# A change to a kernel

A Trainium2 kernel in raw Bass. Each change is traced through the code before it is run; then its result is given, and at the end why.

## The inputs

From the reference program:

~~~python
kernel_name = 'mk_gnn_resnorm_d1_gnn_r32_069fb0'
_drawn_inputs = setup_inputs
def setup_inputs(seed: int=0):
    np.random.seed(seed)
    _w = jnp.asarray
    def _rec_inputs():
        import jax
        import jax.numpy as jnp
        _gk = jax.random.key(seed)
        x = -0.0003713 + 1 * jax.random.normal(jax.random.fold_in(_gk, 1), (3125, 128), jnp.float32)
        src = jax.random.randint(jax.random.fold_in(_gk, 2), (50000,), 0, 3125, jnp.int32)
        dst = jnp.minimum((3125 * jax.random.uniform(jax.random.fold_in(_gk, 3), (50000,)) ** 2.0).astype(jnp.int32), 99999)
        _o = jnp.argsort(dst, stable=True)
        src = src[_o]
        dst = dst[_o]
        edge_type_16 = jax.random.randint(jax.random.fold_in(_gk, 12), (50000,), 0, 16, jnp.int32)
        return (x, src, dst, edge_type_16)
    x, src, dst, edge_type_16 = _rec_inputs()
    def _L0_gnn_setup():
        import jax, jax.numpy as jnp
        import numpy as np
        N_NODES = 3125
        N_EDGES = 18750
        D_IN = 128
        D_OUT = 128
        N_REL = 16
        N_BASES = 8
        key = jax.random.key(seed)
        ks = jax.random.split(key, 6)
        x = jax.random.normal(ks[0], (N_NODES, D_IN), dtype=jnp.float32)
        edge_index = jax.random.randint(ks[1], (2, N_EDGES), 0, N_NODES, dtype=jnp.int64)
        edge_type = jax.random.randint(ks[2], (N_EDGES,), 0, N_REL, dtype=jnp.int64)
        b_lim = float(np.sqrt(6.0 / (D_IN + D_OUT)))
        c_lim = float(np.sqrt(6.0 / (N_REL + N_BASES)))
        w_lim = float(np.sqrt(6.0 / (D_IN + D_OUT)))
        bases = jax.random.uniform(ks[3], (N_BASES, D_IN, D_OUT), jnp.float32, -b_lim, b_lim)
        coefficients = jax.random.uniform(ks[4], (N_REL, N_BASES), jnp.float32, -c_lim, c_lim)
        w_self = jax.random.uniform(ks[5], (D_OUT, D_IN), jnp.float32, -w_lim, w_lim)
        return {'x': x, 'edge_index': edge_index, 'edge_type': edge_type, 'bases': bases, 'coefficients': coefficients, 'w_self': w_self}
    _L0_gnn_all = _L0_gnn_setup()
    _L0_gnn_in = {k: v for k, v in _L0_gnn_all.items() if k in ('bases', 'coefficients', 'w_self')}
    del _L0_gnn_all
    return {'x': x, 'src': src, 'dst': dst, 'edge_type_16': edge_type_16, 'L0_gnn_bases': _L0_gnn_in['bases'], 'L0_gnn_coefficients': _L0_gnn_in['coefficients'], 'L0_gnn_w_self': _L0_gnn_in['w_self']}
def setup_inputs(seed=0):
    import zlib
    import numpy as np
    out = dict(_drawn_inputs(seed))
    spreads = {}
    factors = {}
    for name, (base, spread) in spreads.items():
        noise = np.random.default_rng([zlib.crc32(name.encode()), seed]).standard_normal(out[name].shape)
        drawn = base * np.exp(spread * noise) if base else spread * noise
        out[name] = jnp.asarray(drawn.astype(out[name].dtype))
    for name, factor in factors.items():
        out[name] = (out[name] * factor).astype(out[name].dtype)
    return out
~~~

## The kernel

This version passes the check below.

~~~python
from contextlib import ExitStack
import concourse.bass as bass
from concourse import mybir
F32 = mybir.dt.float32
F16 = mybir.dt.float16
BF16 = mybir.dt.bfloat16
I32 = mybir.dt.int32
ALU = mybir.AluOpType
ACT = mybir.ActivationFunctionType
AX_X = mybir.AxisListType.X
P = 128
NODES = 3125
D = 128
TYPES = 16
BASES = 8
EDGES = 50000
EPS = 1e-5
NB = -(-NODES // P)
NFULL = NODES // P
NLAST = NODES - NFULL * P
BLOCK = 256
BLOCKS = -(-NODES // BLOCK)
EP = 125
EJ = EDGES // EP
TILES = (EDGES + BLOCKS * (P - 1)) // P
TP = TILES + TILES % 2
BANK = 512
YCOLS = TYPES * D
YC = YCOLS // BANK
SHIFT = NODES * TYPES * BLOCK // 2
DIGIT = 4096
RY = 4
RP = 16
EARLY = 9
PLACED = (NB - EARLY) * RP
SU = 8
SCATTER_ROUNDS = (EJ - PLACED) // (2 * SU)
GU = 8
RG = 2 * GU
IC = P // BASES
IH = D // IC
def rgcn(nc, x, src, dst, etype, bases, coefs, w_self, out):
    ctx = ExitStack()
    with ctx:
        def sb(name, shape, dt):
            return ctx.enter_context(nc.sbuf_tensor(name, shape, dt))
        def sem(name):
            return ctx.enter_context(nc.semaphore(name))
        weights = nc.dram_tensor("weights", (TYPES, D, D), F32).ap()
        table = nc.dram_tensor("table", (NODES * TYPES, D), F32).ap()
        slots = nc.dram_tensor("slots", (P * TP, 1), F32).ap()
        x_sb = sb("x_sb", [P, NB, D], F32)
        xT = sb("xT", [P, NB, P], F32)
        bases_sb = sb("bases_sb", [P, IH, D], F32)
        coef_bc = sb("coef_bc", [P, TYPES, BASES], F32)
        own_i = sb("own_i", [P, BASES], I32)
        own_s = sb("own_s", [P, BASES], I32)
        own = sb("own", [P, BASES], F32)
        same_i = sb("same_i", [P, IC], I32)
        same_m = sb("same_m", [P, IC], I32)
        same = sb("same", [P, IC], F32)
        coef_own = sb("coef_own", [P, TYPES, BASES], F32)
        coef_col = sb("coef_col", [P, TYPES], F32)
        mix = sb("mix", [P, TYPES, IC], F32)
        xcur = sb("xcur", [P, 2, P], F32)
        wself = sb("wself", [P, D], F32)
        wselfT = sb("wselfT", [P, D], F32)
        W = sb("W", [P, TYPES, D], F32)
        ytile = sb("ytile", [P, RY, YCOLS], F32)
        wmix = ytile[:, RY - 1, :].rearrange("p (a c) -> p a c", a=2)
        diag = sb("diag", [P, P], F32)
        ident = sb("ident", [P, P], F32)
        before = sb("before", [P, P], F32)
        ones = sb("ones", [P, P], F32)
        ones_row = sb("ones_row", [P, EJ], F32)
        zeros = sb("zeros", [P, TP], F32)
        iota_slot = sb("iota_slot", [P, P], F16)
        iota_tile = sb("iota_tile", [P, TP], F16)
        iota_row = sb("iota_row", [P, BLOCK], F32)
        iota_t1 = sb("iota_t1", [1, TP], F32)
        src_i = sb("src_i", [EP, EJ], I32)
        dst_i = sb("dst_i", [EP, EJ], I32)
        type_i = sb("type_i", [EP, EJ], I32)
        blk_i = sb("blk_i", [EP, EJ], I32)
        blk_h = sb("blk_h", [EP, EJ], BF16)
        row_i = sb("row_i", [EP, EJ], I32)
        inblk = sb("inblk", [EP, BLOCKS, EJ], BF16)
        rank_all = sb("rank", [P, BLOCKS, EJ], F32)
        rank = rank_all[0:EP, :, :]
        offs = sb("offs", [EP, BLOCKS], F32)
        need_i = sb("need_i", [P, BLOCKS], I32)
        need_t = sb("need_t", [P, BLOCKS], I32)
        need_f = sb("need_f", [P, BLOCKS], F32)
        ends = sb("ends", [P, BLOCKS], F32)
        starts = sb("starts", [P, BLOCKS], F32)
        pos_f = sb("pos_f", [EP, EJ], F32)
        pos_i = sb("pos_i", [EP, EJ], I32)
        tile_i = sb("tile_i", [EP, EJ], I32)
        slot_i = sb("slot_i", [EP, EJ], I32)
        tile_f = sb("tile_f", [EP, EJ], F32)
        slot_f = sb("slot_f", [EP, EJ], F32)
        addr_i = sb("addr_i", [EP, EJ], I32)
        word0 = sb("word0", [EP, EJ], F32)
        word1 = sb("word1", [EP, EJ], F32)
        word = sb("word", [EP, EJ], F32)
        wdig_i = sb("wdig_i", [EP, EJ], I32)
        hi_i = sb("hi_i", [EP, EJ], I32)
        lo_i = sb("lo_i", [EP, EJ], I32)
        hi_f = sb("hi_f", [EP, EJ], F32)
        lo_f = sb("lo_f", [EP, EJ], F32)
        tblk_a = sb("tblk_a", [1, TP], F32)
        tblk_b = sb("tblk_b", [1, TP], F32)
        tblk_i = sb("tblk_i", [1, TP], I32)
        ends_i = sb("ends_i", [1, BLOCKS], I32)
        dst_w = sb("dst_w", [EP, EJ], F32)
        type_w = sb("type_w", [EP, EJ], F32)
        row_w = sb("row_w", [EP, EJ], F32)
        word_pos = sb("word_pos", [EP, EJ], F32)
        zeros_h = sb("zeros_h", [P, TP], F16)
        oneslot = sb("oneslot", [EP, RP, P], F16)
        slotoh = sb("slotoh", [EP, RP, 2, P], F16)
        tileoh = sb("tileoh", [EP, RP, TP], F16)
        sD = sb("sD", [P, TP], F32)
        sw0 = sb("sw0", [P, TP], F32)
        sw = sb("sw", [P, TP], F32)
        sneg = sb("sneg", [P, TP], F32)
        sval = sb("sval", [P, TP], I32)
        sidx = sb("sidx", [P, TP], I32)
        srow_i = sb("srow_i", [P, TP], I32)
        sempty = sb("sempty", [P, TP], F32)
        srow = sb("srow", [P, TP], F32)
        gath = sb("gath", [P, 2, GU, D], F32)
        idx_ring = sb("idx_ring", [P, 2, GU], I32)
        addr_ring = sb("addr_ring", [EP, 2, SU], I32)
        word_ring = sb("word_ring", [EP, 2, SU], F32)
        rowoh = rank_all[:, :, :].rearrange("p k j -> p (k j)")[:, 0:RG * BLOCK].rearrange("p (t r) -> p t r", t=RG)
        in_ytile = ytile[:, :, :].rearrange("p s c -> p (s c)")
        h = in_ytile[:, 0:NB * D].rearrange("p (q f) -> p q f", q=NB)
        normal = in_ytile[:, NB * D:2 * NB * D].rearrange("p (q f) -> p q f", q=NB)
        sq = sb("sq", [P, 4, D], F32)
        hsum = sb("hsum", [P, NB], F32)
        hneg = sb("hneg", [P, NB], F32)
        hvar = sb("hvar", [P, NB], F32)
        hstd = sb("hstd", [P, NB], F32)
        hinv = sb("hinv", [P, NB], F32)
        eps_c = sb("eps_c", [P, 1], F32)
        ps = ctx.enter_context(nc.psum_tensor("ps", [P, 8, BANK], F32))
        acc = ps[:, 0:7, :].rearrange("p b c -> p (b c)")
        ps_hi, ps_lo = ps[:, 4, 0:TP], ps[:, 5, 0:TP]
        ps_before, ps_total = ps[0:EP, 7, 0:BLOCKS], ps[:, 7, BLOCKS:2 * BLOCKS]
        x_loaded = sem("x_loaded")
        bases_loaded = sem("bases_loaded")
        coef_loaded = sem("coef_loaded")
        wself_loaded = sem("wself_loaded")
        src_loaded = sem("src_loaded")
        dst_loaded = sem("dst_loaded")
        consts = sem("consts")
        dve_step = sem("dve_step")
        zero_ready = sem("zero_ready")
        slots_zeroed = sem("slots_zeroed")
        masks = sem("masks")
        xT_made = sem("xT_made")
        xT_copied = sem("xT_copied")
        mix_ready = sem("mix_ready")
        wmix_made = sem("wmix_made")
        wmix_copied = sem("wmix_copied")
        w_stored = [sem(f"w_stored{i}") for i in range(2)]
        w_ready = [sem(f"w_ready{i}") for i in range(2)]
        xcur_ready = sem("xcur_ready")
        rows_ready = sem("rows_ready")
        word_step = sem("word_step")
        word_ready = sem("word_ready")
        digits_ready = sem("digits_ready")
        onehots_ready = sem("onehots_ready")
        ends_ready = sem("ends_ready")
        y_made = sem("y_made")
        y_copied = sem("y_copied")
        y_stored = [sem(f"y_stored{i}") for i in range(RY)]
        ranks_ready = sem("ranks_ready")
        prefix_ready = sem("prefix_ready")
        addr_ready = sem("addr_ready")
        scattered = [sem(f"scattered{i}") for i in range(2)]
        addr_copied = sem("addr_copied")
        idx_copied = sem("idx_copied")
        place_ready = sem("place_ready")
        place_used = sem("place_used")
        slots_loaded = sem("slots_loaded")
        tblk_ready = sem("tblk_ready")
        gathered = [sem(f"gathered{i}") for i in range(RG)]
        rowoh_ready = sem("rowoh_ready")
        summed = sem("summed")
        act_step = sem("act_step")
        std_ready = sem("std_ready")
        normed = sem("normed")
        out_stored = sem("out_stored")
        block = ctx.enter_context(nc.Block())
        CONSTS = 7
        def edge_pieces():
            return [(0, 112), (112, 124), (124, EP)]
        @block.sync
        def _(sp):
            def load_edges(tile, a, s):
                v = a.rearrange("(p j) -> p j", p=EP)
                for lo, hi in edge_pieces():
                    sp.dma_start(tile[lo:hi, :], v[lo:hi, :]).then_inc(s, 16)
            load_edges(src_i, src, src_loaded)
            load_edges(dst_i, dst, dst_loaded)
            load_edges(type_i, etype, dst_loaded)
            sp.wait_ge(zero_ready, 1)
            sp.dma_start(slots.rearrange("(p t) o -> p (t o)", p=P), zeros[:, :]).then_inc(slots_zeroed, 16)
            rows = weights.rearrange("r (i h) o -> (r i) (h o)", h=IH)
            for half in range(2):
                sp.wait_ge(wmix_copied, 2 * (half + 1))
                sp.dma_start(rows[half * P:(half + 1) * P, :], wmix[:, half, :]).then_inc(w_stored[half], 16)
            for half in range(2):
                types = slice(half * TYPES // 2, (half + 1) * TYPES // 2)
                sp.wait_ge(w_stored[half], 16)
                sp.dma_start(W[:, types, :], weights[types, :, :].rearrange("r i o -> i r o")).then_inc(w_ready[half], 16)
            rows = table.rearrange("(n t) o -> n (t o)", t=TYPES)
            with sp.Fori(0, NFULL // RY) as g:
                for s in range(RY):
                    q = g * RY + s
                    sp.wait_ge(y_copied, YC * (q + 1))
                    sp.dma_start(rows[bass.ds(q * P, P), :], ytile[:, s, :]).then_inc(y_stored[s], 16)
            sp.wait_ge(y_copied, YC * NB)
            sp.dma_start(rows[NFULL * P:NODES, :], ytile[0:NLAST, NFULL % RY, :]).then_inc(y_stored[NFULL % RY], 16)
            for half in range(2):
                sp.wait_ge(scattered[half], 16 * SU * SCATTER_ROUNDS)
            sp.dma_start(sD[:, :], slots.rearrange("(p t) o -> p (t o)", p=P)).then_inc(slots_loaded, 16)
            rows = out[0:NFULL * P, :].rearrange("(q p) f -> p q f", p=P)
            for part in range(2):
                tiles = slice(part * NFULL // 2, (part + 1) * NFULL // 2)
                sp.wait_ge(normed, part + 1)
                sp.dma_start(rows[:, tiles, :], normal[:, tiles, :]).then_inc(out_stored, 16)
            sp.wait_ge(normed, 3)
            sp.dma_start(out[NFULL * P:NODES, :], normal[0:NLAST, NFULL, :]).then_inc(out_stored, 16)
            sp.wait_ge(out_stored, 48)
        @block.gpsimd
        def _(pool):
            nc.gpsimd.iota(own_i[:, :], [[-IC, BASES]], channel_multiplier=1).then_inc(consts, 1)
            nc.gpsimd.iota(same_i[:, :], [[-1, IC]], channel_multiplier=1).then_inc(consts, 1)
            nc.gpsimd.iota(diag[:, :], [[1, P]], channel_multiplier=-1,
                           allow_small_or_imprecise_dtypes=True).then_inc(consts, 1)
            nc.gpsimd.iota(iota_slot[:, :], [[1, P]], channel_multiplier=0,
                           allow_small_or_imprecise_dtypes=True).then_inc(consts, 1)
            nc.gpsimd.iota(iota_tile[:, :], [[1, TP]], channel_multiplier=0,
                           allow_small_or_imprecise_dtypes=True).then_inc(consts, 1)
            nc.gpsimd.iota(iota_row[:, :], [[1, BLOCK]], channel_multiplier=0,
                           allow_small_or_imprecise_dtypes=True).then_inc(consts, 1)
            nc.gpsimd.iota(iota_t1[:, :], [[1, TP]], channel_multiplier=0,
                           allow_small_or_imprecise_dtypes=True).then_inc(consts, 1)
            words = [0]
            def wstep(ins):
                words[0] += 1
                ins.then_inc(word_step, 1)
                pool.wait_ge(word_step, words[0])
            pool.wait_ge(dst_loaded, 32 * len(edge_pieces()))
            nc.gpsimd.tensor_scalar(dst_w[:, :], dst_i[:, :], float(TYPES * BLOCK), float(-SHIFT), ALU.mult, ALU.add)
            wstep(nc.gpsimd.tensor_scalar(type_w[:, :], type_i[:, :], float(BLOCK), 0.0, ALU.mult, ALU.add))
            wstep(nc.gpsimd.tensor_tensor(word0[:, :], dst_w[:, :], type_w[:, :], ALU.add))
            pool.wait_ge(rows_ready, 1)
            wstep(nc.gpsimd.tensor_copy(row_w[:, :], row_i[:, :]))
            wstep(nc.gpsimd.tensor_tensor(word1[:, :], word0[:, :], row_w[:, :], ALU.add))
            wstep(nc.gpsimd.tensor_scalar(word_pos[:, :], word1[:, :], 0.0, None, ALU.is_ge))
            nc.gpsimd.tensor_tensor(word[:, :], word1[:, :], word_pos[:, :], ALU.add).then_inc(word_ready, 1)
            pool.wait_ge(word_ready, 1)
            pool.wait_ge(slots_zeroed, 16)
            pool.wait_ge(addr_ready, 1)
            def scatter_rounds(g, first):
                for half in range(2):
                    j = (g * 2 + half) * SU + PLACED
                    if not first:
                        pool.wait_ge(scattered[half], g * (16 * SU))
                    nc.gpsimd.tensor_copy(addr_ring[:, half, :], addr_i[:, bass.ds(j, SU)]).then_inc(addr_copied, 1)
                    nc.gpsimd.tensor_copy(word_ring[:, half, :], word[:, bass.ds(j, SU)]).then_inc(addr_copied, 1)
                    pool.wait_ge(addr_copied, g * 4 + 2 * (half + 1))
                    for s in range(SU):
                        nc.gpsimd.indirect_dma_start(
                            out=slots[:, :],
                            out_offset=bass.IndirectOffsetOnAxis(ap=addr_ring[:, half, s:s + 1], axis=0),
                            in_=word_ring[:, half, s:s + 1], in_offset=None).then_inc(scattered[half], 16)
            scatter_rounds(0, True)
            with pool.Fori(1, SCATTER_ROUNDS) as g:
                scatter_rounds(g, False)
            def gather(half, s):
                nc.gpsimd.indirect_dma_start(
                    out=gath[:, half, s, :], out_offset=None, in_=table[:, :],
                    in_offset=bass.IndirectOffsetOnAxis(ap=idx_ring[:, half, s:s + 1], axis=0)
                ).then_inc(gathered[half * GU + s], 16)
            for s in range(RY):
                pool.wait_ge(y_stored[s], 16 * len(range(s, NB, RY)))
            def gather_round(r, half, n):
                pool.wait_ge(idx_copied, r + 1)
                nc.gpsimd.nop(nofuse=True)
                for s in range(n):
                    gather(half, s)
            gather_round(0, 0, GU)
            gather_round(1, 1, GU)
            with pool.Fori(1, TILES // RG) as g:
                for half in range(2):
                    gather_round(g * 2 + half, half, GU)
            gather_round(TILES // RG * 2, 0, TILES % RG)
        @block.scalar
        def _(act):
            act.dma_start(coef_bc[:, :, :].rearrange("p r b -> p (r b)"),
                          coefs.rearrange("r b -> (r b)").partition_broadcast(P)).then_inc(coef_loaded, 16)
            act.dma_start(bases_sb[:, :, :].rearrange("p h o -> p (h o)"),
                          bases.rearrange("b (i h) o -> (b i) (h o)", h=IH)).then_inc(bases_loaded, 16)
            act.dma_start(wself[:, :], w_self[:, :]).then_inc(wself_loaded, 16)
            act.dma_start(x_sb[:, 0:NFULL, :], x[0:NFULL * P, :].rearrange("(q p) f -> p q f", p=P)).then_inc(x_loaded, 16)
            act.wait_ge(zero_ready, 2)
            act.dma_start(x_sb[0:NLAST, NFULL, :], x[NFULL * P:NODES, :]).then_inc(x_loaded, 16)
            for half in range(2):
                for c in range(2):
                    act.wait_ge(wmix_made, 2 * half + c + 1)
                    nc.scalar.copy(wmix[:, half, c * BANK:(c + 1) * BANK], ps[:, 2 * half + c, :]).then_inc(wmix_copied, 1)
            for g in range(-(-NB // 4)):
                n = min(4, NB - 4 * g)
                act.wait_ge(xT_made, g + 1)
                nc.scalar.copy(xT[:, 4 * g:4 * g + n, :].rearrange("p q n -> p (q n)"),
                               ps[:, 6 + g % 2, 0:n * P]).then_inc(xT_copied, 1)
            act.wait_ge(xT_made, -(-NB // 4) + 1)
            nc.scalar.copy(wselfT[:, :], ps[:, 5, 0:P]).then_inc(xT_copied, 1)
            def next_x(q, s):
                nc.scalar.copy(xcur[:, s, :], xT[:, bass.ds(q, 1), :].rearrange("p o n -> p (o n)")).then_inc(xcur_ready, 1)
            def copy_tile(q, s, ahead=True):
                for c in range(YC):
                    act.wait_ge(y_made, YC * q + c + 1)
                    nc.scalar.copy(ytile[:, s, c * BANK:(c + 1) * BANK], ps[:, c, :]).then_inc(y_copied, 1)
                if ahead:
                    next_x(q + 2, s % 2)
            def digits(j, s):
                act.wait_ge(onehots_ready, j + 1)
                nc.scalar.activation(slotoh[:, s, 0, :], oneslot[:, s, :], ACT.Copy, scale=hi_f[:, bass.ds(j, 1)])
                nc.scalar.activation(slotoh[:, s, 1, :], oneslot[:, s, :], ACT.Copy,
                                     scale=lo_f[:, bass.ds(j, 1)]).then_inc(place_ready, 1)
            act.wait_ge(xT_copied, -(-NB // 4) + 1)
            next_x(0, 0)
            next_x(1, 1)
            for q in range(RY):
                copy_tile(q, q)
            for q in range(RY, EARLY):
                act.wait_ge(y_stored[q % RY], 16 * (q // RY))
                copy_tile(q, q % RY)
            act.wait_ge(digits_ready, 1)
            with act.Fori(0, (NB - EARLY) // RY - 1) as g:
                for u in range(RY):
                    q, s = g * RY + EARLY + u, (EARLY + u) % RY
                    act.wait_ge(y_stored[s], g * 16 + 16 * ((EARLY + u) // RY))
                    copy_tile(q, s)
                    for v in range(RP):
                        digits(g * (RY * RP) + u * RP + v, v)
            for q in range(NB - RY, NB):
                act.wait_ge(y_stored[q % RY], 16 * (q // RY))
                copy_tile(q, q % RY, ahead=q + 2 < NB)
                for v in range(RP):
                    digits((q - EARLY) * RP + v, v)
            steps = [0]
            def step(ins):
                steps[0] += 1
                ins.then_inc(act_step, 1)
                act.wait_ge(act_step, steps[0])
            act.wait_ge(ends_ready, 1)
            for y in y_stored:
                act.wait_ge(y, 16 * (NB // RY))
            for b in range(-(-NB // 4)):
                n = min(4, NB - 4 * b)
                if b < BLOCKS // 2:
                    done = act.value_load(ends_i[0:1, 2 * b + 1:2 * b + 2], min_val=1, max_val=TILES)
                    act.wait_ge(summed, done)
                else:
                    act.wait_ge(summed, TILES)
                for q in range(4 * b, 4 * b + n):
                    last = nc.scalar.activation(h[:, q, :], acc[:, q * D:(q + 1) * D], ACT.Copy, accum_out=hsum[:, q:q + 1])
                step(last)
                step(nc.scalar.mul(hneg[:, 4 * b:4 * b + n], hsum[:, 4 * b:4 * b + n], -1.0 / D))
                for q in range(4 * b, 4 * b + n):
                    last = nc.scalar.activation(sq[:, q % 4, :], h[:, q, :], ACT.Square, bias=hneg[:, q:q + 1],
                                                accum_out=hvar[:, q:q + 1])
                step(last)
                nc.scalar.activation(hstd[:, 4 * b:4 * b + n], hvar[:, 4 * b:4 * b + n], ACT.Sqrt, bias=eps_c[:, 0:1],
                                     scale=1.0 / D).then_inc(std_ready, 1)
        @block.vector
        def _(dve):
            steps = [0]
            def step(ins):
                steps[0] += 1
                ins.then_inc(dve_step, 1)
                dve.wait_ge(dve_step, steps[0])
            nc.vector.memset(zeros[:, :], 0.0).then_inc(zero_ready, 1)
            nc.vector.memset(x_sb[:, NFULL, :], 0.0).then_inc(zero_ready, 1)
            nc.vector.memset(zeros_h[:, :], 0.0)
            nc.vector.memset(ones_row[:, :], 1.0)
            nc.vector.memset(eps_c[:, :], EPS)
            nc.vector.memset(ones[:, :], 1.0).then_inc(masks, 1)
            dve.wait_ge(consts, CONSTS)
            nc.vector.tensor_scalar(ident[:, :], diag[:, :], 0.0, None, ALU.is_equal).then_inc(masks, 1)
            nc.vector.tensor_scalar(before[:, :], diag[:, :], 0.0, None, ALU.is_gt).then_inc(masks, 1)
            dve.wait_ge(masks, 3)
            nc.vector.tensor_scalar(own_s[:, :], own_i[:, :], IC.bit_length() - 1, None, ALU.arith_shift_right)
            step(nc.vector.tensor_scalar(same_m[:, :], same_i[:, :], IC - 1, None, ALU.bitwise_and))
            nc.vector.tensor_scalar(own[:, :], own_s[:, :], 0.0, None, ALU.is_equal)
            step(nc.vector.tensor_scalar(same[:, :], same_m[:, :], 0.0, None, ALU.is_equal))
            dve.wait_ge(coef_loaded, 16)
            step(nc.vector.tensor_tensor(coef_own[:, :, :], coef_bc[:, :, :], own[:, :].unsqueeze(1).broadcast_to([P, TYPES, BASES]),
                                         ALU.mult))
            step(nc.vector.tensor_reduce(coef_col[:, :], coef_own[:, :, :], AX_X, ALU.add))
            nc.vector.tensor_tensor(mix[:, :, :], coef_col[:, :].unsqueeze(2).broadcast_to([P, TYPES, IC]),
                                    same[:, :].unsqueeze(1).broadcast_to([P, TYPES, IC]), ALU.mult).then_inc(mix_ready, 1)
            dve.wait_ge(src_loaded, 16 * len(edge_pieces()))
            nc.vector.tensor_scalar(row_i[:, :], src_i[:, :], BLOCK - 1, None, ALU.bitwise_and).then_inc(rows_ready, 1)
            step(nc.vector.tensor_scalar(blk_i[:, :], src_i[:, :], BLOCK.bit_length() - 1, None, ALU.arith_shift_right))
            step(nc.vector.tensor_copy(blk_h[:, :], blk_i[:, :]))
            for k in range(BLOCKS):
                last = nc.vector.tensor_scalar(inblk[:, k, :], blk_h[:, :], float(k), None, ALU.is_equal)
            step(last)
            for k in range(BLOCKS):
                last = nc.vector.tensor_tensor_scan(rank[:, k, :], ones_row[0:EP, :], inblk[:, k, :], 0.0, ALU.mult, ALU.add)
            last.then_inc(ranks_ready, 1)
            dve.wait_ge(prefix_ready, 1)
            step(nc.vector.tensor_scalar(need_i[:, :], ps_total, float(P - 1), None, ALU.add))
            step(nc.vector.tensor_scalar(need_t[:, :], need_i[:, :], P.bit_length() - 1, None, ALU.arith_shift_right))
            step(nc.vector.tensor_copy(need_f[:, :], need_t[:, :]))
            step(nc.vector.tensor_tensor_scan(ends[:, :], ones_row[:, 0:BLOCKS], need_f[:, :], 0.0, ALU.mult, ALU.add))
            step(nc.vector.tensor_tensor(starts[:, :], ends[:, :], need_f[:, :], ALU.subtract))
            step(nc.vector.scalar_tensor_tensor(offs[:, :], starts[0:EP, :], float(P), ps_before, ALU.mult, ALU.add))
            def sorted_slots(lo, hi):
                for k in range(BLOCKS):
                    last = nc.vector.scalar_tensor_tensor(rank[:, k, lo:hi], rank[:, k, lo:hi], offs[:, k:k + 1],
                                                          inblk[:, k, lo:hi], ALU.add, ALU.mult)
                step(last)
                step(nc.vector.tensor_reduce(pos_f[:, lo:hi], rank[:, :, lo:hi].rearrange("p k j -> p j k"), AX_X, ALU.add))
                step(nc.vector.tensor_scalar(pos_i[:, lo:hi], pos_f[:, lo:hi], -1.0, None, ALU.add))
                nc.vector.tensor_scalar(tile_i[:, lo:hi], pos_i[:, lo:hi], P.bit_length() - 1, None, ALU.arith_shift_right)
                step(nc.vector.tensor_scalar(slot_i[:, lo:hi], pos_i[:, lo:hi], P - 1, None, ALU.bitwise_and))
            sorted_slots(PLACED, EJ)
            nc.vector.scalar_tensor_tensor(addr_i[:, PLACED:], slot_i[:, PLACED:], float(TP), tile_i[:, PLACED:],
                                           ALU.mult, ALU.add).then_inc(addr_ready, 1)
            sorted_slots(0, PLACED)
            nc.vector.tensor_copy(tile_f[:, 0:PLACED], tile_i[:, 0:PLACED])
            step(nc.vector.tensor_copy(slot_f[:, 0:PLACED], slot_i[:, 0:PLACED]))
            dve.wait_ge(word_ready, 1)
            step(nc.vector.tensor_scalar(wdig_i[:, :], word[:, :], float(DIGIT // 2), None, ALU.add))
            nc.vector.tensor_scalar(hi_i[:, :], wdig_i[:, :], DIGIT.bit_length() - 1, None, ALU.arith_shift_right)
            step(nc.vector.tensor_scalar(lo_i[:, :], wdig_i[:, :], DIGIT - 1, None, ALU.bitwise_and))
            nc.vector.tensor_copy(hi_f[:, :], hi_i[:, :])
            nc.vector.tensor_scalar(lo_f[:, :], lo_i[:, :], float(-DIGIT // 2), None, ALU.add).then_inc(digits_ready, 1)
            def place(j, s):
                nc.vector.tensor_scalar(oneslot[:, s, :], iota_slot[0:EP, :], slot_f[:, bass.ds(j, 1)], None, ALU.is_equal)
                nc.vector.tensor_scalar(tileoh[:, s, :], iota_tile[0:EP, :], tile_f[:, bass.ds(j, 1)], None,
                                        ALU.is_equal).then_inc(onehots_ready, 1)
            for j in range(RP):
                place(j, j)
            with dve.Fori(1, PLACED // RP) as g:
                for s in range(RP):
                    j = g * RP + s
                    dve.wait_ge(place_used, j - (RP - 1))
                    place(j, s)
            dve.wait_ge(place_used, PLACED)
            dve.wait_ge(slots_loaded, 16)
            step(nc.vector.scalar_tensor_tensor(sw0[:, :], ps_hi, float(DIGIT), sD[:, :], ALU.mult, ALU.add))
            step(nc.vector.tensor_tensor(sw[:, :], ps_lo, sw0[:, :], ALU.add))
            step(nc.vector.scalar_tensor_tensor(sneg[:, :], sw[:, :], 0.0, sw[:, :], ALU.is_gt, ALU.subtract))
            step(nc.vector.tensor_scalar(sval[:, :], sneg[:, :], -1.0, float(SHIFT), ALU.mult, ALU.add))
            step(nc.vector.tensor_scalar(sidx[:, :], sval[:, :], BLOCK.bit_length() - 1, None, ALU.arith_shift_right))
            nc.vector.tensor_copy(idx_ring[:, 0, :], sidx[:, 0:GU]).then_inc(idx_copied, 1)
            nc.vector.tensor_copy(idx_ring[:, 1, :], sidx[:, GU:2 * GU]).then_inc(idx_copied, 1)
            nc.vector.tensor_scalar(sempty[:, :], sw[:, :], 0.0, float(2 * BLOCK), ALU.is_equal, ALU.mult)
            step(nc.vector.tensor_scalar(srow_i[:, :], sval[:, :], BLOCK - 1, None, ALU.bitwise_and))
            step(nc.vector.tensor_tensor(srow[:, :], srow_i[:, :], sempty[:, :], ALU.add))
            def copy_indices(r, half, n):
                nc.vector.tensor_copy(idx_ring[:, half, 0:n], sidx[:, bass.ds(r * GU, n)]).then_inc(idx_copied, 1)
            def row_onehot(t, s):
                nc.vector.tensor_scalar(rowoh[:, s, :], iota_row[:, :], srow[:, bass.ds(t, 1)], None,
                                        ALU.is_equal).then_inc(rowoh_ready, 1)
            for t in range(2):
                row_onehot(t, t)
            step(nc.vector.tensor_scalar(tblk_a[:, :], iota_t1[:, :], ends[0:1, 0:1], None, ALU.is_ge))
            now, other = tblk_a, tblk_b
            for k in range(1, BLOCKS - 1):
                step(nc.vector.scalar_tensor_tensor(other[:, :], iota_t1[:, :], ends[0:1, k:k + 1], now[:, :], ALU.is_ge, ALU.add))
                now, other = other, now
            nc.vector.tensor_scalar(tblk_i[:, :], now[:, :], float(BLOCK), None, ALU.mult).then_inc(tblk_ready, 1)
            nc.vector.tensor_scalar(ends_i[:, :], ends[0:1, :], 1.0, None, ALU.max).then_inc(ends_ready, 1)
            for t in range(2, RG):
                row_onehot(t, t)
            with dve.Fori(1, TILES // RG) as g:
                for half in range(2):
                    r = g * 2 + half
                    dve.wait_ge(summed, r * GU - GU)
                    copy_indices(r, half, GU)
                    for s in range(GU):
                        row_onehot(r * GU + s, half * GU + s)
            dve.wait_ge(summed, (TILES // GU - 1) * GU)
            copy_indices(TILES // GU, 0, TILES % GU)
            for t in range(TILES // RG * RG, TILES):
                row_onehot(t, t % RG)
            def normalise(first, end, banks, parts):
                dve.wait_ge(std_ready, banks)
                step(nc.vector.reciprocal(hinv[:, first:end], hstd[:, first:end]))
                for q in range(first, end):
                    last = nc.vector.tensor_scalar(normal[:, q, :], h[:, q, :], hneg[:, q:q + 1], hinv[:, q:q + 1],
                                                   ALU.add, ALU.mult)
                    if (q + 1 - first) % ((end - first) // parts) == 0:
                        last.then_inc(normed, 1)
            normalise(0, NFULL, NFULL // 4, 2)
            normalise(NFULL, NB, NFULL // 4 + 1, 1)
        @block.tensor
        def _(pe):
            pe.wait_ge(mix_ready, 1)
            pe.wait_ge(bases_loaded, 16)
            for half in range(2):
                for c in range(2):
                    nc.tensor.matmul(ps[:, 2 * half + c, :],
                                     mix[:, half * TYPES // 2:(half + 1) * TYPES // 2, :].rearrange("p r i -> p (r i)"),
                                     bases_sb[:, c * IH // 2:(c + 1) * IH // 2, :].rearrange("p h o -> p (h o)"),
                                     start=True, stop=True).then_inc(wmix_made, 1)
            pe.wait_ge(masks, 3)
            pe.wait_ge(x_loaded, 32)
            for g in range(-(-NB // 4)):
                n = min(4, NB - 4 * g)
                if g >= 2:
                    pe.wait_ge(xT_copied, g - 1)
                for i in range(n):
                    last = nc.tensor.transpose(ps[:, 6 + g % 2, i * P:(i + 1) * P], x_sb[:, 4 * g + i, :], ident[:, :])
                last.then_inc(xT_made, 1)
            pe.wait_ge(wself_loaded, 16)
            nc.tensor.transpose(ps[:, 5, 0:P], wself[:, :], ident[:, :]).then_inc(xT_made, 1)
            def prefix():
                pe.wait_ge(xT_copied, -(-NB // 4))
                pe.wait_ge(ranks_ready, 1)
                nc.tensor.matmul(ps_before, before[0:EP, 0:EP], rank[:, :, EJ - 1], start=True, stop=True)
                nc.tensor.matmul(ps_total, ones[0:EP, :], rank[:, :, EJ - 1], start=True, stop=True).then_inc(prefix_ready, 1)
            prefix()
            def table_tile(q, s, first=False):
                pe.wait_ge(xcur_ready, q + 1)
                for c in range(YC):
                    if first and c % 2 == 0:
                        pe.wait_ge(w_ready[c // 2], 16)
                    if not first:
                        pe.wait_ge(y_copied, YC * q + c - (YC - 1))
                    nc.tensor.matmul(ps[:, c, :], xcur[:, s, :], W[:, c * 4:(c + 1) * 4, :].rearrange("p r o -> p (r o)"),
                                     start=True, stop=True).then_inc(y_made, 1)
            pe.wait_ge(wmix_copied, 4)
            table_tile(0, 0, True)
            with pe.Fori(0, (EARLY - 1) // 2) as g:
                table_tile(g * 2 + 1, 1)
                table_tile(g * 2 + 2, 0)
            for ps_digit in (ps_hi, ps_lo):
                nc.tensor.matmul(ps_digit, zeros_h[:, 0:P], zeros_h[:, :], start=True, stop=False, skip_group_check=True)
            def place(j, s):
                pe.wait_ge(place_ready, j + 1)
                nc.tensor.matmul(ps_hi, slotoh[:, s, 0, :], tileoh[:, s, :], start=False, stop=False, skip_group_check=True)
                nc.tensor.matmul(ps_lo, slotoh[:, s, 1, :], tileoh[:, s, :], start=False, stop=False,
                                 skip_group_check=True).then_inc(place_used, 1)
            with pe.Fori(0, (NB - EARLY) // 2) as g:
                for u in range(2):
                    table_tile(g * 2 + EARLY + u, (EARLY + u) % 2)
                    for v in range(RP):
                        place(g * (2 * RP) + u * RP + v, v)
            pe.wait_ge(idx_copied, 1)
            pe.wait_ge(y_copied, YC * NB)
            for q in range(NB):
                nc.tensor.matmul(acc[:, q * P:(q + 1) * P], xT[:, q, :], wselfT[:, :], start=(q % 4 == 0), stop=False,
                                 skip_group_check=True)
                nc.tensor.matmul(acc[:, q * P:(q + 1) * P], xT[:, q, :], ident[:, :], start=False, stop=False,
                                 skip_group_check=True)
            def add_tile(g, s):
                t = g * RG + s
                col = pe.value_load(tblk_i[0:1, bass.ds(t, 1)], min_val=0, max_val=(BLOCKS - 1) * BLOCK)
                pe.wait_ge(rowoh_ready, t + 1)
                pe.wait_ge(gathered[s], 16 * (g + 1))
                for c in range(BLOCK // P):
                    last = nc.tensor.matmul(acc[:, bass.ds(col + c * P, P)], rowoh[:, s, c * P:(c + 1) * P],
                                            gath[:, s // GU, s % GU, :], start=False, stop=False, skip_group_check=True)
                last.then_inc(summed, 1)
            pe.wait_ge(tblk_ready, 1)
            with pe.Fori(0, TILES // RG) as g:
                for s in range(RG):
                    add_tile(g, s)
            for s in range(TILES % RG):
                add_tile(TILES // RG, s)
def kernel(x, src, dst, edge_type_16, L0_gnn_bases, L0_gnn_coefficients, L0_gnn_w_self):
    import numpy as np
    import concourse.bacc as bacc
    from concourse.bass_utils import run_bass_kernel_spmd
    nc = bacc.Bacc("TRN2", target_bir_lowering=False, num_devices=1)
    named = dict(x=x, src=src, dst=dst, etype=edge_type_16, bases=L0_gnn_bases, coefs=L0_gnn_coefficients,
                 w_self=L0_gnn_w_self)
    arrays, args = {}, []
    for name, a in named.items():
        a = np.ascontiguousarray(a)
        arrays[f"in_{name}"] = a
        args.append(nc.dram_tensor(f"in_{name}", a.shape, mybir.dt.from_np(a.dtype), kind="ExternalInput").ap())
    out = nc.dram_tensor("out_0", (NODES, D), F32, kind="ExternalOutput").ap()
    rgcn(nc, *args, out)
    r = run_bass_kernel_spmd(nc, [arrays], core_ids=[0])
    return r.results[0]["out_0"]
~~~

## The check

Each version is built for the chip and then run in the instruction-level simulator with its race detector on. The run must end, and the outputs must be finite and agree with the reference within bounds. A version can fail by a data race, a semaphore race, a deadlock, NaN or inf, wrong values, a read of memory that it has not written, or a refusal by the build. The simulator fills memory that was never written with NaN and refuses most reads of bytes that still belong to an earlier tile.

## Change 1, to the kernel above

~~~diff
--- before.py
+++ after.py
@@ -30,11 +30,14 @@
 SHIFT = NODES * TYPES * BLOCK // 2
 DIGIT = 4096
 RY = 4
-RP = 16
+RP = 15
+DVE_DIGITS = (1, 4, 7, 10, 13)
+ACT_DIGITS = [v for v in range(RP) if v not in DVE_DIGITS]
 EARLY = 9
 PLACED = (NB - EARLY) * RP
 SU = 8
 SCATTER_ROUNDS = (EJ - PLACED) // (2 * SU)
+assert SCATTER_ROUNDS * 2 * SU == EJ - PLACED
 GU = 8
 RG = 2 * GU
 IC = P // BASES
@@ -329,7 +332,8 @@
                     nc.scalar.copy(ytile[:, s, c * BANK:(c + 1) * BANK], ps[:, c, :]).then_inc(y_copied, 1)
                 if ahead:
                     next_x(q + 2, s % 2)
-            def digits(j, s):
+            def digits(n, s):
+                j = n * RP + s
                 act.wait_ge(onehots_ready, j + 1)
                 nc.scalar.activation(slotoh[:, s, 0, :], oneslot[:, s, :], ACT.Copy, scale=hi_f[:, bass.ds(j, 1)])
                 nc.scalar.activation(slotoh[:, s, 1, :], oneslot[:, s, :], ACT.Copy,
@@ -348,13 +352,13 @@
                     q, s = g * RY + EARLY + u, (EARLY + u) % RY
                     act.wait_ge(y_stored[s], g * 16 + 16 * ((EARLY + u) // RY))
                     copy_tile(q, s)
-                    for v in range(RP):
-                        digits(g * (RY * RP) + u * RP + v, v)
+                    for v in ACT_DIGITS:
+                        digits(g * RY + u, v)
             for q in range(NB - RY, NB):
                 act.wait_ge(y_stored[q % RY], 16 * (q // RY))
                 copy_tile(q, q % RY, ahead=q + 2 < NB)
-                for v in range(RP):
-                    digits((q - EARLY) * RP + v, v)
+                for v in ACT_DIGITS:
+                    digits(q - EARLY, v)
             steps = [0]
             def step(ins):
                 steps[0] += 1
@@ -446,7 +450,13 @@
             nc.vector.tensor_copy(hi_f[:, :], hi_i[:, :])
             nc.vector.tensor_scalar(lo_f[:, :], lo_i[:, :], float(-DIGIT // 2), None, ALU.add).then_inc(digits_ready, 1)
             def place(j, s):
-                nc.vector.tensor_scalar(oneslot[:, s, :], iota_slot[0:EP, :], slot_f[:, bass.ds(j, 1)], None, ALU.is_equal)
+                slot = slot_f[:, bass.ds(j, 1)]
+                if s in DVE_DIGITS:
+                    for d, digit in enumerate((hi_f, lo_f)):
+                        nc.vector.tensor_scalar(slotoh[:, s, d, :], iota_slot[0:EP, :], slot, digit[:, bass.ds(j, 1)],
+                                                ALU.is_equal, ALU.mult)
+                else:
+                    nc.vector.tensor_scalar(oneslot[:, s, :], iota_slot[0:EP, :], slot, None, ALU.is_equal)
                 nc.vector.tensor_scalar(tileoh[:, s, :], iota_tile[0:EP, :], tile_f[:, bass.ds(j, 1)], None,
                                         ALU.is_equal).then_inc(onehots_ready, 1)
             for j in range(RP):
@@ -548,8 +558,12 @@
                 table_tile(g * 2 + 2, 0)
             for ps_digit in (ps_hi, ps_lo):
                 nc.tensor.matmul(ps_digit, zeros_h[:, 0:P], zeros_h[:, :], start=True, stop=False, skip_group_check=True)
-            def place(j, s):
-                pe.wait_ge(place_ready, j + 1)
+            def place(n, s):
+                j = n * RP + s
+                if s in DVE_DIGITS:
+                    pe.wait_ge(onehots_ready, j + 1)
+                else:
+                    pe.wait_ge(place_ready, n * len(ACT_DIGITS) + ACT_DIGITS.index(s) + 1)
                 nc.tensor.matmul(ps_hi, slotoh[:, s, 0, :], tileoh[:, s, :], start=False, stop=False, skip_group_check=True)
                 nc.tensor.matmul(ps_lo, slotoh[:, s, 1, :], tileoh[:, s, :], start=False, stop=False,
                                  skip_group_check=True).then_inc(place_used, 1)
@@ -557,7 +571,7 @@
                 for u in range(2):
                     table_tile(g * 2 + EARLY + u, (EARLY + u) % 2)
                     for v in range(RP):
-                        place(g * (2 * RP) + u * RP + v, v)
+                        place(g * 2 + u, v)
             pe.wait_ge(idx_copied, 1)
             pe.wait_ge(y_copied, YC * NB)
             for q in range(NB):
@@ -565,9 +579,13 @@
                                  skip_group_check=True)
                 nc.tensor.matmul(acc[:, q * P:(q + 1) * P], xT[:, q, :], ident[:, :], start=False, stop=False,
                                  skip_group_check=True)
-            def add_tile(g, s):
+            def block_columns(t, n):
+                _, cols = nc.values_load_multi_w_load_instructions(
+                    tblk_i[0:1, bass.ds(t, n)], engines=[mybir.EngineType.PE], min_val=0, max_val=(BLOCKS - 1) * BLOCK,
+                    skip_runtime_bounds_check_because="it is a count of up to BLOCKS - 1 blocks times BLOCK")
+                return cols
+            def add_tile(g, s, col):
                 t = g * RG + s
-                col = pe.value_load(tblk_i[0:1, bass.ds(t, 1)], min_val=0, max_val=(BLOCKS - 1) * BLOCK)
                 pe.wait_ge(rowoh_ready, t + 1)
                 pe.wait_ge(gathered[s], 16 * (g + 1))
                 for c in range(BLOCK // P):
@@ -576,10 +594,11 @@
                 last.then_inc(summed, 1)
             pe.wait_ge(tblk_ready, 1)
             with pe.Fori(0, TILES // RG) as g:
-                for s in range(RG):
-                    add_tile(g, s)
-            for s in range(TILES % RG):
-                add_tile(TILES // RG, s)
+                for s0 in range(0, RG, GU):
+                    for i, col in enumerate(block_columns(g * RG + s0, GU)):
+                        add_tile(g, s0 + i, col)
+            for s, col in enumerate(block_columns(TILES // RG * RG, TILES % RG)):
+                add_tile(TILES // RG, s, col)
 def kernel(x, src, dst, edge_type_16, L0_gnn_bases, L0_gnn_coefficients, L0_gnn_w_self):
     import numpy as np
     import concourse.bacc as bacc
~~~

### Trace

1. The hunks, in order.
   - Constants: `RP` goes from 16 to 15, `DVE_DIGITS` and `ACT_DIGITS` appear, and an assert on `SCATTER_ROUNDS` is added. This resizes `oneslot`, `slotoh`, `tileoh` and moves `PLACED`.
   - ACT `digits(n, s)`: `j = n * RP + s`, waiting on `onehots_ready`.
   - ACT callers: they run only `ACT_DIGITS`, so `place_ready` gets fewer increments.
   - DVE `place`: for five slots it writes `slotoh` directly from `slot_f`, `hi_f`, `lo_f`.
   - PE `place(n, s)`: it waits on `onehots_ready` or `place_ready`; its caller passes `g * 2 + u`.
   - PE `block_columns`: one batched load of 8 or 3 entries of `tblk_i` replaces `pe.value_load` per tile.

2. Constants. NB = 25, so `PLACED` = 16 * 15 = 240. EJ = 400 leaves 160 columns, and 160 / 16 = 10 rounds, so the assert holds. Round g = 9, half 1 starts at j = 19 * 8 + 240 = 392 and ends at 400. `addr_i[:, PLACED:]` is written from 240 before `addr_ready`. The SP waits become 16 * 8 * 10 = 1280 per half, and each half gets 80 increments of 16. Columns 0..239 go through the matmuls. Every edge is covered once. The rings shrink, so space is no concern.

3. ACT counts. `ACT_DIGITS` is 0,2,3,5,6,8,9,11,12,14, ten entries. The Fori has 16 // 4 - 1 = 3 trips, giving n = 0..11, and the tail q = 21..24 gives n = 12..15. First wait: n = 0, s = 0 needs `onehots_ready` 1. Middle: n = 7, s = 8 gives j = 113 and wait 114. Last: n = 15, s = 14 gives j = 239 and wait 240. DVE makes 15 + 15 * 15 = 240 increments. This agrees.

4. PE counts. Trips g = 0..7 with u = 0,1 give n = 0..15. For an ACT slot the wait is n * 10 + index + 1: n = 0, s = 0 needs 1; n = 7, s = 8 needs 76; n = 15, s = 14 needs 160, and ACT gives 16 * 10 = 160. For a DVE slot, n = 0, s = 1 needs `onehots_ready` 2, whose increment sits on the `tileoh` write after both `slotoh` writes. Each semaphore has a single incrementing engine and only rises. No ambiguous wait appears.

5. Can a ring slot be overwritten early? DVE waits for `place_used` at j - 14. At j = 16 (s = 1) that is 2, so place 1 has been read by PE. At j = 239 it is 225, covering place 224 in slot 14. For an ACT slot, the same count implies ACT's read of `oneslot`, since PE waited on `place_ready`. ACT's own write of `slotoh` follows `onehots_ready`, which follows that `place_used`. The ring closes.

6. Can it block? DVE runs up to 15 places ahead. The ACT digits of n come after `copy_tile(n + 9)`, which waits on `y_made` from `table_tile(n + 9)`, issued by PE before the places of n. PE's DVE-slot places need nothing from ACT. DVE at j = 15 needs only place 0. No cycle.

7. Operands of the new `tensor_scalar`: fp16 `iota_slot` input, two fp32 [125, 1] pointer scalars, fp16 output in SBUF. The Trainium skill's Vector engine page allows two pointer scalars when their dtypes match, and here they do. The values are `(iota == slot) * digit`; the low digit lies in -2048..2047, exact in fp16, and the high digit gets the same rounding that ACT's fp16 output had. Legal and numerically the same.

8. Who writes `hi_f` and `lo_f`, and how does the new DVE read see it? The writers are `nc.vector.tensor_copy(hi_f[:, :], hi_i[:, :])` and `nc.vector.tensor_scalar(lo_f[:, :], ...).then_inc(digits_ready, 1)`. Neither is wrapped in `step`. In the earlier version only ACT read them, after `act.wait_ge(digits_ready, 1)`. Now DVE reads them in `place`. Is there a DVE wait in between? The initial loop is `for j in range(RP): place(j, j)` with no wait at all. `place(0, 0)` issues `oneslot` and `tileoh`; `place(1, 1)` then reads `hi_f[:, 1]` and `lo_f[:, 1]`. Places 4, 7, 10 and 13 do the same.

9. Does an earlier wait cover it? The last DVE wait is the `step` on `lo_i`, issued before `hi_f` and `lo_f` were written. Their completion is observed by nobody on DVE. `slot_f` and `tile_f` are covered by an earlier `step`; these two tensors are not. From j = 15 on, `place_used` orders them through PE and ACT's wait on `digits_ready`, so the fault is confined to the first five DVE digit places.

10. Does queue order suffice? The Trainium skill's Vector engine page says that the drain does not make a same-engine read-after-write safe, and that a `[P,1]` scalar operand was read stale with no semaphore. It adds that one intervening DVE op removed the measured staleness. Here three ops lie between each writer and its first reader, so silicon may well give right values. A detector that orders by semaphores still sees an unordered pair. Elsewhere the kernel puts a `step` or another wait between every DVE producer and its DVE reader (`slot_f`, `srow`, `hinv`, `sidx`), so no printed line shows such a pair being accepted.

11. Batched column loads. `pe.wait_ge(tblk_ready, 1)` precedes all of them. Loads start at t = 0, 8, ..., 392, then 400 with length 403 % 16 = 3, ending at 403 within TP = 404. The largest column is 3072 + 128 + 128 = 3328, within 3584. Eight live registers are needed on PE; the register limit and the helper's return form are not printed, so they stay a small build risk.

12. Weighing. Ring counts, sums and bounds agree. The fault met is the unguarded DVE read of `hi_f` and `lo_f` at `place(1, 1)`, present on every schedule as a missing ordering. The values would probably be right, so the expected report is a data race on these tensors. The remaining doubt is whether the detector accepts in-order DVE with ops in between.

Verdict before the run: it fails with a data race (chance of passing: 27 in 100).

### Result

The version failed with a data race.

~~~text
RaceCondition: Single-core race (core 0)
READ(hi_f) without proper synchronization with prior op WRITE(hi_f) which is DVE instruction #91, but this READ is only synchronized with DVE instructions through #90.
Prior Instruction I-1625 : DVE TensorCopy wait:S[dve_step]>=24 out=[dt.float32@hi_f_set:[[400, 125], [1, 400]]] in=[dt.int32@hi_i_set:[[400, 125], [1, 400]]] 
Current Instruction I-1629 : DVE TensorScalarPtr out=[dt.float16@slotoh_set+256:[[3840, 125], [1, 128]]] in=[dt.float16@iota_slot_set:[[128, 125], [1, 128]], dt.float32@slot_f_set+1:[[400, 125], [1, 1]], dt.float32@hi_f_set+1:[[400, 125], [1, 1]]] op0=AluOpType.is_equal reverse0=False op1=AluOpType.mult reverse1=False apply_transpose=False is_tensor_scalar_addr=False is_scalar_tensor_tensor=False is_tensor_tensor_scan=False negate_second_output=False 
~~~

## Trying a fix

Steps 8 and 9 already found this fault: I-1625 is the tensor_copy into hi_f, DVE #91, and I-1629 reads hi_f at column 1 for place(1, 1), with DVE known only through #90. The unguarded lo_f read is the same slip, so one wait after both writes must cover them.

~~~diff
--- before.py
+++ after.py
@@ -450,4 +450,5 @@
             nc.vector.tensor_copy(hi_f[:, :], hi_i[:, :])
             nc.vector.tensor_scalar(lo_f[:, :], lo_i[:, :], float(-DIGIT // 2), None, ALU.add).then_inc(digits_ready, 1)
+            dve.wait_ge(digits_ready, 1)
             def place(j, s):
                 slot = slot_f[:, bass.ds(j, 1)]
~~~

The increment of digits_ready sits on the lo_f write, and hi_f is written before it on the same queue, as tile_f is before the step on slot_f. The wait therefore covers both tensors for every later place. Nothing it waits for depends on another engine's later work, and no count changes. What remains is a second fault hidden behind the first, most likely in the batched loads of tblk_i on PE. Chance of passing: 90 in 100.

The patched version passed the check.

The run confirms that this wait closes the race and that no second fault hid behind it in the check; the patched version was not run on a chip. The patch cures the fault and keeps the whole change. Since `place(0, 0)` reads neither digit tensor, the same wait between `place(0, 0)` and `place(1, 1)` would do as well.

## Why change 1 failed

The message shows this same-engine read of `hi_f` without proper synchronization with its writer: such a read on DVE needs a wait or an explicit drain that covers its writer. The Trainium skill's Vector engine page agrees that the drain emitted after every DVE op does not make such a read safe.

On a chip, the same page measured that one intervening DVE op removes the staleness. Three ops lie between each writer and its first reader, so stale data is unlikely; not run. The earlier kernel was protected because only ACT read these tensors, after its own wait.

The trace in hindsight. Steps 8 and 9 decided the case and hold: one asked who writes the two digit tensors and found no DVE wait before their first DVE reader, the other placed the end of the coverage at the `step` on `lo_i`.

The failing run settles step 12's doubt: the detector does not accept DVE order with ops in between. The patched version keeps the 15-slot ring and the batched loads, so the check also accepts those, and step 11's register risk did not stop the build. Step 10's "silicon may well give right values" remains a guess, not run.

To carry over. When work moves from one engine to the engine that produced its operands, check that a wait or an explicit drain on that engine covers those writes before its first read, a wait either directly or through another engine that waited for them; the old reader's wait alone does not order the new one.
